# A change to a kernel

A Trainium2 kernel in raw Bass. Each change is traced through the code before it is run; then its result is given, and at the end why.

## The kernel

This version passes the check below. Parts that the changes do not touch are left out, as marked.

~~~python
from contextlib import ExitStack
import concourse.bass as bass
from concourse import mybir
F32 = mybir.dt.float32
F32R = mybir.dt.float32r
F16 = mybir.dt.float16
I32 = mybir.dt.int32
ALU = mybir.AluOpType
ACT = mybir.ActivationFunctionType
AX = mybir.AxisListType
N = 1250
D = 1024
# ... lines 13 to 21 left out
RPAD = 10240
# ... lines 23 to 35 left out
        self.h, self.step, self.n, self.at, self.total = h, step, 0, {}, 0
    def tick(self, *key):
        self.n += self.step
        self.at[key] = self.n
        return self.h, self.step
    def __call__(self, *key):
        return self.h, self.at[key] if Signal.counted else self.at.get(key, 0)
    def now(self):
        return self.h, self.n
# ... lines 45 to 49 left out
        self.turn, self.holds = 0, [None] * 8
    def take(self, *key, n=8, b=None):
        if b is None:
            b = self.turn % n
            self.turn += 1
        self.of[key], self.former[key], self.holds[b] = b, self.holds[b], key
        return self.tiles[b]
    def empty(self, *key):
        return self.out[self.former[key]] if Signal.counted else self.out[None]
    def at(self, *key):
        return self.tiles[self.of.get(key, 0)]
    def taken_out(self, signal, *key):
        h, step = signal.tick("bank", *key)
        self.out[key] = signal.now()
        return h, step
class Waits:
    def __init__(self, e):
        self.e, self.seen = e, {}
    def wait_ge(self, h, v):
        if v > self.seen.get(h, 0):
            self.seen[h] = v
            self.e.wait_ge(h, v)
class Rehearsal:
    def op(self, *a, **k):
        return self
    wait_ge = then_inc = dma_start = indirect_dma_start = matmul = transpose = activation = mul = memset = op
    affine_select = iota = tensor_copy = tensor_tensor = tensor_scalar = scalar_tensor_tensor = tensor_reduce = op
    reciprocal = bn_stats = bn_aggr = op
def dedupe_groups(t0, n):
    return [list(range(g, min(g + 4, t0 + n))) for g in range(t0, t0 + n, 4)]
DUP0 = [(ts, slice(17 * q, 17 * q + 17) if ts[-1] == 17 * q + 16 else None)
        for q in range(10) for ts in dedupe_groups(17 * q, 17)]
DUP1 = [(ts, slice(34 * q, 34 * q + 34) if ts[-1] == 34 * q + 33 else None)
        for q in range(5) for ts in dedupe_groups(34 * q, 34)]
def program(nc, x, xt, src, dst, ety, w0, b0, ws0, wn0, bb0, ws1, wn1, bb1, rmsw, wdown, wl, wr, att, wup, wupt,
            wrel, root, bias, wgate, bgate, out):
    ctx = ExitStack()
    with ctx:
        def at(name, shape, dt, kb):
            return nc.alloc_sbuf_tensor_at(name, shape, dt, offset=BASE + int(kb * KB))
        def dram(name, shape, dt=F32):
            return nc.dram_tensor(name, shape, dt, kind="Internal").ap()
        T0 = [dram(f"T0_{i}", (TPAD, N)) for i in range(3)]
        TR = dram("TR", (RPAD, N))
        EM = dram("EM", (TPAD, N * 4))
        X1 = dram("X1", (N, D))
        X2 = dram("X2", (N, D))
        HD = dram("HD", (N, D))
        ZD = dram("ZD", (N, D))
        BD = dram("BD", (N, N))
        XW = dram("XW", (2, 8, 128, N))
        WW = dram("WW", (2, 8, 128, 2, 2, 128))
        GD = dram("GD", (128, 2, N))
        XL = dram("XL", (N, 256))
        XR = dram("XR", (N, 256))
        signals = []
        def steps(name):
            s = Signal(ctx.enter_context(nc.semaphore(name)))
            signals.append(s)
            return s
        def landed(name):
            s = Signal(ctx.enter_context(nc.semaphore(name)), 16)
            signals.append(s)
            return s
# ... lines 114 to 120 stand in the diff
        w_in, t_out = [landed(f"w_in{i}") for i in range(2)], [landed(f"t_out{i}") for i in range(5)]
        t_in, h_in = [landed(f"t_in{i}") for i in range(5)], [landed(f"h_in{i}") for i in range(NL)]
        z_in, x2_out = [landed(f"z_in{i}") for i in range(NZ)], [landed(f"x2_out{i}") for i in range(NZ)]
        wd_in, xl_out, ed_out = landed("wd_in"), landed("xl_out"), landed("ed_out")
        w2_in, wut_in = [landed(f"w2_in{i}") for i in range(3)], landed("wut_in")
        xw_out, ww_out = [landed(f"xw_out{i}") for i in range(3)], [landed(f"ww_out{i}") for i in range(2)]
        rows_in, em_put = [landed(f"rows_in{i}") for i in range(2)], landed("em_put")
        em_in, bd_in = [landed(f"em_in{i}") for i in range(2)], [landed(f"bd_in{i}") for i in range(2)]
        wu_in, x2_in, bg_in, acc_in = landed("wu_in"), landed("x2_in"), landed("bg_in"), landed("acc_in")
        ws_in, gd_out, gd_in = [landed(f"ws_in{i}") for i in range(6)], landed("gd_out"), landed("gd_in")
        tr_in, w3_in = [landed(f"tr_in{i}") for i in range(NA)], [landed(f"w3_in{i}") for i in range(3)]
        xs_in, out_put = [landed(f"xs_in{i}") for i in range(3)], [landed(f"out_put{i}") for i in range(8)]
        psum = Banks([ctx.enter_context(nc.psum_tensor(f"ps{i}", [128, 512], F32)) for i in range(8)], P.h)
        ident = at("ident", [128, 128], F32, 0)
# ... lines 135 to 140 stand in the diff
        adr = at("adr", [EP, 2, ET], I32, 10.375)
        ef = at("ef", [EP, 3, ET], F32, 11.75)
        key = at("key", [EP, 2, ET], F32, 13.75)
        dup = at("dup", [EP, 2, ET], F32, 15.125)
        tt = [at(f"tt{i}", [128, 256], F32, 11.75 + i) for i in range(5)]
        trash_i = at("trash_i", [128, 2], I32, 17.5)
        trash = at("trash", [128, 2], F32, 17.53125)
        onesf = at("onesf", [128, 2], F32, 17.59375)
        rw = at("rw", [128, 8], F32, 17.625)
        brel = at("brel", [128, 8], F32, 17.65625)
        bg = at("bg", [128, 8], F32, 17.6875)
        ident16 = at("ident16", [128, 128], F16, 17.71875)
        deg = at("deg", [128, 10], F32, 17.96875)
        dis = at("dis", [128, 10], F32, 18.03125)
        dinv = at("dinv", [128, 10], F32, 18.09375)
        rms = at("rms", [128, 10], F32, 18.15625)
        t10 = at("t10", [128, 10], F32, 18.21875)
        mvb = at("mvb", [128, NT, 2], F32, 18.28125)
        rsd = at("rsd", [128, NT], F32, 18.375)
        vpe = at("vpe", [128, NT], F32, 18.4375)
        nmr = at("nmr", [128, NT], F32, 18.5)
        stb = at("stb", [128, NT, 4, 6], F32, 18.5625)
        onesb = at("onesb", [128, 128], F32R, 18.5625)
        O = 19.5
        eqj = at("eqj", [EP, 8, 125], F16, O + 186.25)
        wt = at("wt", [128, 8, D], F32, O + 40)
        xin = at("xin", [128, 8, N], F32, O + 72)
        yraw = at("yraw", [128, NT, D], F32, O)
        bp = at("bp", [128, NT, N], F32R, O + 137)
        slab = [at(f"slab{i}", [128, N], F32, O + 111.5 + 5 * i) for i in range(5)]
        dgj = at("dgj", [128, 2, 128], F32, O + 120)
        dgp = at("dgp", [128, 2, NT], F32, O + 121)
        yhi = at("yhi", [128, NT, D], F32R, O + 40)
        ylo = at("ylo", [128, NT, D], F32R, O + 80)
        xT = at("xT", [128, 8, N], F32, O)
        xtl = at("xtl", [128, 8, N], F32R, O)
        xth = at("xth", [128, 8, N], F32R, O + 39.25)
        am = at("am", [128, NT, N], F32R, O + 78.5)
        zt = [at(f"zt{i}", [128, D], F32, kb) for i, kb in enumerate((3, 11.75, O + 128, O + 132))]
        hhi = at("hhi", [128, NT, 256], F32R, O + 127.5)
        hlo = at("hlo", [128, NT, 256], F32R, O + 137.5)
        wb = [at(f"wb{i}", [128, 2, 8, 256], F32R, O + 147.5 + 16 * i) for i in range(2)]
        wp = [at(f"wp{i}", [128, 8, 128], F32, O + 179.5 + 4 * i) for i in range(2)]
        lt = [at(f"lt{i}", [128, D], F32, O + 163.5 + 4 * i) for i in range(NL)]
        zl = [at(f"zl{i}", [128, D], F32, kb) for i, kb in enumerate(
            (11.75, O + 147.5, O + 151.5, O + 155.5, O + 159.5, O + 179.5, O + 183.5))]
        t3 = [at("t31", [128, 256], F32, 1), at("t32", [128, 256], F32, 2), tt[4]]
        wd = at("wd", [128, 8, 256], F32, O + 127.5)
        wlr = at("wlr", [128, 2, 2, 256], F32, O + 135.5)
        xd = at("xd", [128, 2, N], F32, O + 94.5)
        wds = at("wds", [128, 2, 8, 256], F32R, O + 78.5)
        xlx = at("xlx", [128, NT, 4, 65], F32, O + 150)
        xrn = at("xrn", [128, NT, 256], F32, O + 160.25)
        atb = at("atb", [128, 256], F32, O + 171)
        zg = at("zg", [128, NT, 256], F32, O + 104.5)
        zh = at("zh", [128, NT, 256], F32, O + 114.5)
        ed = at("ed", [128, NT, 4], F32, O + 187.5)
        wraw2 = [at(f"wraw2{i}", [128, 8, 128], F32, O + 172.25 + 4 * i) for i in range(3)]
        whl2 = [at(f"whl2{i}", [128, 2, 8, 128], F32R, O + 78.5 + 8 * i) for i in range(3)]
        wut = at("wut", [128, 8, 256], F32, O + 104.5)
        wus = at("wus", [128, 2, 8, 256], F32R, O + 112.5)
        ones = at("ones", [128, 128], F32, 0.5)
        wmean = at("wmean", [128, 256], F32, 15.75)
        xw_t = [at(f"xw_t{i}", [128, 418], F32, 1 + 1.65625 * i) for i in range(3)]
# ... lines 205 to 209 left out
        eb = [at(f"eb{i}", [128, N, 4], F32, O + 19.75 * i) for i in range(2)]
        pb = [at(f"pb{i}", [128, N], F32, O + 40 + 4.90625 * i) for i in range(6)]
        pt = [at(f"pt{i}", [128, 4, 128], F32, O + 128 + 2 * i) for i in range(NPT)]
        gn = at("gn", [128, NT, 256], F32, O + 160.25)
        gT = at("gT", [128, 2, N], F32, O + 170.25)
# ... lines 215 to 217 left out
        nb = [at(f"nb{i}", [128, N], F32, 1 + 5 * i) for i in range(2)]
# ... lines 219 to 224 left out
        acc = at("acc", [128, 8, N], F32, O + 121)
# ... lines 226 to 231 left out
        rsb = at("rsb", [128, N], F32, O + 182.75)
# ... lines 233 to 254 left out
        def tensor(pe):
# ... lines 256 to 265 left out
            def equal_keys(n, ts):
                ps = psum.take("eq", n, ts[0], n=5)
                w.wait_ge(*V("key"))
                w.wait_ge(*G("const"))
                w.wait_ge(*psum.empty("eq", n, ts[0]))
                for m, t in enumerate(ts):
                    i = pe.matmul(ps[0:EP, 125 * m:125 * m + 125], key[:, n, t:t + 1].broadcast_to([EP, EP]),
# ... lines 273 to 419 left out
            for g, (i, h) in enumerate(heads):
                r, s = ROWS[i], (4 * i + h) % 6
                if h < 3:
                    w.wait_ge(*G("weighed", i, h))
# ... lines 424 to 469 left out
            for h in range(2):
                if h == 0:
                    for g in range(3):
# ... lines 473 to 475 left out
                        for m, i in enumerate(groups_of(g)):
                            r = ROWS[i]
                            ins = pe.matmul(ps[:, 128 * m:128 * m + r], rsd[0:r, i:i + 1].broadcast_to([r, 128]),
# ... lines 479 to 573 left out
        def vector(dve):
# ... lines 575 to 577 left out
                w.wait_ge(*V.now())
                dve.bn_aggr(mvb[0:r, i, :], stb[0:r, i, 0:n, :].rearrange("p a b -> p (a b)")).then_inc(*V.tick())
            w.wait_ge(*edges("edges"))
            dve.tensor_copy(ef[:, :, :], ei[:, :, :]).then_inc(*V.tick("ef"))
            w.wait_ge(*G("const"))
            dve.tensor_copy(trash[:, :], trash_i[:, :]).then_inc(*V.tick())
            dve.tensor_copy(ident16[:, :], ident[:, :]).then_inc(*V.tick())
            w.wait_ge(*V("ef"))
            dve.scalar_tensor_tensor(out=key[:, 0, :], in0=ef[:, 1, :], scalar=float(N), in1=ef[:, 0, :],
                                     op0=ALU.mult, op1=ALU.add).then_inc(*V.tick())
            dve.scalar_tensor_tensor(out=key[:, 1, :], in0=ef[:, 2, :], scalar=float(N), in1=ef[:, 0, :],
                                     op0=ALU.mult, op1=ALU.add).then_inc(*V.tick())
            w.wait_ge(*V.now())
            dve.scalar_tensor_tensor(out=key[:, 1, :], in0=key[:, 1, :], scalar=float(N), in1=ef[:, 1, :],
                                     op0=ALU.mult, op1=ALU.add).then_inc(*V.tick("key"))
            eq_turn = [0]
            def equal_keys(n, ts, whole):
                w.wait_ge(*P("eq", n, ts[0]))
                w.wait_ge(*V("key"))
                ps = psum.at("eq", n, ts[0])
                for m, t in enumerate(ts):
                    pv, j = ps[0:EP, 125 * m:125 * m + 125], eq_turn[0] % 8
                    eq_turn[0] += 2
                    w.wait_ge(V.h, max(V.n - 6, 0))
                    dve.tensor_scalar(out=eqj[:, j, :], in0=pv, scalar1=key[:, n, t:t + 1], scalar2=0.0, op0=ALU.is_equal,
                                      op1=ALU.add, accum_out=cnt[:, n, t:t + 1]).then_inc(*V.tick())
                    s = psum.taken_out(V, "eq", n, ts[0]) if t == ts[-1] else V.tick()
                    dve.scalar_tensor_tensor(out=eqj[:, j + 1, :], in0=pv, scalar=key[:, n, t:t + 1], in1=lmask[0:EP, 0:125],
                                             op0=ALU.is_equal, op1=ALU.mult, accum_out=dup[:, n, t:t + 1]).then_inc(*s)
                if whole is None:
                    return
                s = whole
                w.wait_ge(*V.now())
                dve.tensor_scalar(out=dup[:, n, s], in0=dup[:, n, s], scalar1=1.0, scalar2=None, op0=ALU.min).then_inc(*V.tick())
                dve.tensor_scalar(out=ef[:, n, s], in0=key[:, n, s], scalar1=trash[0:EP, n:n + 1], scalar2=-1.0,
                                  op0=ALU.subtract, op1=ALU.mult).then_inc(*V.tick())
                w.wait_ge(*V.now())
                dve.tensor_tensor(ef[:, n, s], ef[:, n, s], dup[:, n, s], ALU.mult).then_inc(*V.tick())
                w.wait_ge(*V.now())
                dve.tensor_tensor(adr[:, n, s], ef[:, n, s], key[:, n, s], ALU.add).then_inc(*V.tick("adr", n, ts[-1]))
            def project(n):
                i, j = n // 2, n % 2
                r, c = ROWS[i], slice(512 * j, 512 * j + 512)
                w.wait_ge(*P("y", n))
                w.wait_ge(*b_in("b0"))
                dve.tensor_tensor(yraw[0:r, i, c], psum.at("y", n)[0:r, :], bc[0:r, c], ALU.add).then_inc(
                    *psum.taken_out(V, "y", n))
            for ts, whole in DUP0:
                equal_keys(0, ts, whole)
            dve.memset(mvb[:, :, :], 1.0).then_inc(*V.tick())
            more = iter(DUP1)
            for n in range(16):
                project(n)
                for ts, whole in [g for _, g in zip(range(3), more)]:
                    equal_keys(1, ts, whole)
            for ts, whole in more:
                equal_keys(1, ts, whole)
            dve.tensor_copy(onesb[:, :], onesf[:, 0:1].broadcast_to([128, 128])).then_inc(*V.tick("onesb"))
            dve.memset(deg[:, :], 1.0).then_inc(*V.tick())
            for k in range(NT):
                r = ROWS[k]
                s0, s1, s2 = (slab[(3 * k + n) % 5] for n in range(3))
                w.wait_ge(*slab_in[3 * k % 5](3 * k))
                w.wait_ge(*slab_in[(3 * k + 1) % 5](3 * k + 1))
# ... lines 642 to 647 stand in the diff
                blk = bp[0:r, k, 128 * k:128 * k + r]
                dve.tensor_tensor(blk, blk.bitcast(F32), ident[0:r, 0:r], ALU.add).then_inc(*V.tick("bp", k))
                if k == 0:
                    for n in range(16, 20):
                        project(n)
            w.wait_ge(*V.now())
            dve.memset(dgp[:, :, :], 0.0).then_inc(*V.tick())
            w.wait_ge(*P("rowsum"))
            for i in range(NT):
                m = 0
                for c, (c0, cn) in enumerate(CH):
                    lo, hi = max(128 * i, c0), min(128 * i + ROWS[i], c0 + cn)
                    if lo < hi:
                        w.wait_ge(*V.now())
                        dve.scalar_tensor_tensor(
                            out=dgj[:, m, 0:hi - lo], in0=psum.at("rowsum", c)[:, lo - c0:hi - c0], scalar=1.0,
                            in1=ident[:, lo - 128 * i:hi - 128 * i], op0=ALU.mult, op1=ALU.mult,
                            accum_out=dgp[:, m, i:i + 1]).then_inc(*V.tick())
                        m += 1
            for c in range(3):
                psum.out["rowsum", c] = V.now()
            w.wait_ge(*V.now())
            dve.tensor_tensor(dgp[:, 0, :], dgp[:, 0, :], dgp[:, 1, :], ALU.add).then_inc(*V.tick())
            w.wait_ge(*V.now())
            dve.tensor_copy(deg[:, 0:9], dgp[:, 0, 0:9]).then_inc(*V.tick())
            dve.tensor_copy(deg[0:98, 9:10], dgp[0:98, 0, 9:10]).then_inc(*V.tick("deg"))
            rsqrt(dve, w, dis[:, :], deg[:, :], t10[:, :], "dis")
            w.wait_ge(*V("rsqrt", "dis"))
            for j in range(2):
                c = slice(512 * j, 512 * j + 512)
                for i in range(NT):
                    r = ROWS[i]
                    w.wait_ge(*A("yhi", i, j))
                    dve.scalar_tensor_tensor(out=ylo[0:r, i, c], in0=yraw[0:r, i, c], scalar=dis[0:r, i:i + 1],
                                             in1=yhi[0:r, i, c].bitcast(F32), op0=ALU.mult,
                                             op1=ALU.subtract).then_inc(*V.tick("y", i, j))
            w.wait_ge(*V("bp", 9))
            dve.tensor_scalar(out=dinv[:, 0:9], in0=dinv[:, 0:9], scalar1=1.0, scalar2=None, op0=ALU.max).then_inc(*V.tick())
            dve.tensor_scalar(out=dinv[0:98, 9:10], in0=dinv[0:98, 9:10], scalar1=1.0, scalar2=None,
                              op0=ALU.max).then_inc(*V.tick())
            w.wait_ge(*V.now())
            dve.reciprocal(dinv[:, 0:9], dinv[:, 0:9]).then_inc(*V.tick())
            dve.reciprocal(dinv[0:98, 9:10], dinv[0:98, 9:10]).then_inc(*V.tick("dinv"))
            def turned_rows(stage, i):
                r = ROWS[i]
                for h in range(2):
                    pv = four(psum.at(stage, i, h), r)
                    s = (slice(None), slice(4 * h, 4 * h + 4), slice(128 * i, 128 * i + r))
                    w.wait_ge(*A(stage, i, h))
                    t = psum.taken_out(V, stage, i, h)
                    V.at[stage, i] = V.n
                    dve.tensor_tensor(xtl[s], pv, xth[s].bitcast(F32), ALU.subtract).then_inc(*t)
            for i in range(NT):
                r, a = ROWS[i], i % NX
                w.wait_ge(*x_in[a](i))
                for j in range(2):
                    c = slice(512 * j, 512 * j + 512)
                    w.wait_ge(*P("z", i, j))
                    dve.scalar_tensor_tensor(out=zt[a][0:r, c], in0=psum.at("z", i, j)[0:r, :], scalar=dis[0:r, i:i + 1],
                                             in1=zt[a][0:r, c], op0=ALU.mult, op1=ALU.add).then_inc(
                        *psum.taken_out(V, "z", i, j))
                    w.wait_ge(*V.now())
                    dve.bn_stats(stb[0:r, i, j, :], zt[a][0:r, c]).then_inc(*V.tick())
# ... lines 711 to 819 left out
            for i in range(NT):
                turned_rows("x2T", i)
                if i == 3:
                    w.wait_ge(*wd_in("atb"))
                    w.wait_ge(*P("so", 1, 3, 9))
                    dve.tensor_tensor(wd[:, :, :], wd[:, :, :], rw[:, :, None].broadcast_to([128, 8, 256]),
# ... lines 826 to 871 left out
            dve.tensor_tensor(wut[:, :, :], wut[:, :, :], wmean[:, None, :].broadcast_to([128, 8, 256]),
# ... lines 873 to 889 left out
            for b in range(ET // NB):
# ... lines 891 to 899 left out
                dve.tensor_tensor(zl_, zr_, atb[0:EP, None, :].broadcast_to([EP, NB, 256]), ALU.mult).then_inc(*V.tick())
# ... lines 901 to 918 left out
            def normalise(i):
# ... lines 920 to 928 left out
                dve.tensor_tensor(gn[0:r, i, :].rearrange("p (h d) -> p h d", h=4), pv[:, :, 0:64],
                                  rd[0:r, a, :, None].broadcast_to([r, 4, 64]), ALU.mult).then_inc(*t)
# ... lines 931 to 1030 left out
            for n, (h, rel) in enumerate(HALVES):
# ... lines 1032 to 1046 left out
                for o in range(8):
                    s = 8 * n + o
                    for c, (o0, cn) in enumerate(HC[h]):
# ... lines 1050 to 1057 left out
                        if rel == 0:
                            w.wait_ge(*bg_in("bg"))
                            w.wait_ge(*G("root", 8 * h + o))
# ... lines 1061 to 1084 left out
            for h in range(2):
# ... lines 1086 to 1092 left out
                for o in range(8):
                    s = 8 * (16 + h) + o
                    xa = xs[(8 * h + o) % 3]
                    for c, (o0, cn) in enumerate(HC[h]):
# ... lines 1097 to 1101 left out
                        w.wait_ge(*G("xs", h, o))
# ... lines 1103 to 1126 left out
        def scalar(act):
# ... lines 1128 to 1284 left out
            w.wait_ge(*em_fill("em"))
            for i in range(NT):
                r, a0 = ROWS[i], 128 * i * (N + 1)
                w.wait_ge(*V("ed", i))
                act.dma_start(diag[a0:a0 + (r - 1) * (N + 1) + 1:N + 1, :], ed[0:r, i, :]).then_inc(*ed_out.tick("last"))
# ... lines 1290 to 1408 left out
            def load_g(h):
                u = HW[h]
                w.wait_ge(*G("graw", h))
# ... lines 1412 to 1421 left out
                    high3(8 * n + o + 2)
                    if n == 15 and o == 2:
                        load_g(0)
                    if n < 15 and o < 5:
                        load_counts(n + 1, 2 * o)
                        load_counts(n + 1, 2 * o + 1)
            def to_rows(i):
                r, to = ROWS[i], on[i % 2] if i < 5 else on_end[i - 5]
                for j in range(2):
                    w.wait_ge(*P("out", i, j))
                    if i < 5:
                        if i >= 2:
                            w.wait_ge(*out_put[i % 2](i - 2))
                    else:
                        w.wait_ge(*V("r", 1, 1))
                    t = psum.taken_out(A, "out", i, j)
                    A.at["out", i, j] = A.n
                    act.activation(to[0:r, 512 * j:512 * j + 512], psum.at("out", i, j)[0:r, :], ACT.Copy).then_inc(*t)
            def put_out(i0, i1):
                root_of(rsd[:, i0:i1], vpe[:, i0:i1], V("vpe", "rs4", i0), "rs4", i0)
                for i in range(i0, i1):
                    if i % 2:
                        r, to = ROWS[i], on[i % 2] if i < 5 else on_end[i - 5]
                        w.wait_ge(*V("rs4", i0))
                        w.wait_ge(*A.now())
                        act.activation(to[0:r, :], to[0:r, :], ACT.Identity, scale=rsd[0:r, i:i + 1],
                                       bias=nmr[0:r, i:i + 1]).then_inc(*A.tick("outn", i))
            for h in range(2):
                w.wait_ge(*(V("u") if h == 0 else V("r", 0, 1)))
                w.wait_ge(*(P("wm", 15, 7, 1) if h == 0 else P("x3", 0, 7, 1)))
                for c, (o0, cn) in enumerate(HC[h]):
                    for f in range(8):
                        copy(mh[:, f, o0:o0 + cn], acc[:, f, 640 * h + o0:640 * h + o0 + cn], "mh", 16 + h, f, c)
                if h:
                    load_g(1)
                for o in range(8):
                    if 8 * (16 + h) + o + 2 < 144:
                        high3(8 * (16 + h) + o + 2)
                    for c, (o0, cn) in enumerate(HC[h]):
                        q = (2 * 8 * (16 + h) + 2 * o + c) % 3
                        n = 16 * h + 2 * o + c
                        w.wait_ge(*(V("r", n - 3) if n >= 3 else V("u")))
                        act.activation(tmp[q][:, 0:cn], acc[:, o, 640 * h + o0:640 * h + o0 + cn], ACT.Tanh).then_inc(
                            *A.tick("tanh", h, o, c))
                    if h == 1 and 0 < o < 6:
                        to_rows(o - 1)
                        put_out(o - 1, o)
            for i0, i1 in ((5, 8), (8, 10)):
                for i in range(i0, i1):
                    to_rows(i)
                put_out(i0, i1)
        def gpsimd(pool):
            w = Waits(pool)
            pool.memset(zero[:, :], 0.0).then_inc(*G.tick("zero"))
            pool.memset(neg[:, :], NEG).then_inc(*G.tick("neg"))
            pool.memset(ident[:, :], 0.0).then_inc(*G.tick("ident"))
            pool.memset(lmask[:, :], 1.0).then_inc(*G.tick("lmask"))
            w.wait_ge(*G("ident"))
            pool.affine_select(out=ident[:, :], in_=ident[:, :], compare_op=ALU.not_equal, fill=1.0, base=0,
                               pattern=[[-1, 128]], channel_multiplier=1).then_inc(*G.tick())
            w.wait_ge(*G("lmask"))
            pool.affine_select(out=lmask[:, :], in_=lmask[:, :], compare_op=ALU.is_gt, fill=0.0, base=0,
                               pattern=[[-1, 128]], channel_multiplier=1).then_inc(*G.tick())
# ... lines 1485 to 1490 stand in the diff
                    out=flat, out_offset=bass.IndirectOffsetOnAxis(ap=adr[:, n, t:t + 1], axis=0),
                    in_=cnt[:, n, t:t + 1], in_offset=None, bounds_check=bound, oob_is_err=True, compute_op=ALU.add)
            for t, n in enumerate(ORDER):
                if n == 0:
                    w.wait_ge(*t0_fill0("t0"))
                else:
                    w.wait_ge(*paced[0]("t0", n))
                    w.wait_ge(*paced[1]("t0", n))
# ... lines 1499 to 1505 stand in the diff
                add_counts(TR, 1, t, RPAD * N - 1).then_inc(*tr_add.tick("last"))
            def put_logits(t):
                w.wait_ge(*V("ee", t // NB))
                w.wait_ge(*ed_out("last"))
                w.wait_ge(*em_put.now())
                pool.indirect_dma_start(
                    out=diag, out_offset=bass.IndirectOffsetOnAxis(ap=adr[:, 0, t:t + 1], axis=0),
                    in_=ee[:, t, :], in_offset=None, bounds_check=TPAD * N - 1, oob_is_err=True).then_inc(*em_put.tick("last"))
            w.wait_ge(*xl_out("last"))
            for t in range(ET):
                a, m = (t // NB) % 2, t % NB
                if t // NB >= 2:
                    w.wait_ge(*V("ee", t // NB - 2))
                for to, table, row in ((gl, XL, 0), (gr, XR, 1)):
                    pool.indirect_dma_start(
                        out=to[a][:, m, :], out_offset=None, in_=table,
                        in_offset=bass.IndirectOffsetOnAxis(ap=ei[:, row, t:t + 1], axis=0)).then_inc(
                        *rows_in[a].tick(t // NB))
                if t >= LAG:
                    put_logits(t - LAG)
            for t in range(ET - LAG, ET):
                put_logits(t)
            for i, h in heads:
                if h < 3:
                    r, a, n = ROWS[i], i % 2, (4 * i + h) % 6
                    w.wait_ge(*A("exp", i, h))
                    w.wait_ge(*bd_in[a](i))
                    pool.tensor_tensor(pb[n][0:r, :], pb[n][0:r, :], nb[a][0:r, :], ALU.mult).then_inc(*G.tick("weighed", i, h))
            for n in range(16):
                if n == 0:
                    w.wait_ge(*P("s9"))
                    w.wait_ge(*V("s9"))
                    w.wait_ge(*A("s9"))
                if n == 2:
                    w.wait_ge(*P("z3", 9, 1))
                if n >= 6:
                    w.wait_ge(*P("root", n - 6, HC[(n - 6) // 8][1][0]))
                pool.dma_start(ws[n % 6][:, :, :, :], WW[0, n % 8]).then_inc(*ws_in[n % 6].tick("root", n))
            for n in range(16):
                h, o = n // 8, n % 8
                av = acc[:, o, 640 * h:640 * h + HW[h]]
                w.wait_ge(*V("root", n))
                w.wait_ge(*A("rsb"))
                pool.tensor_tensor(av, av, rsb[:, 640 * h:640 * h + HW[h]], ALU.mult).then_inc(*G.tick("root", n))
            def load_g(h):
                w.wait_ge(*gd_in("gd", h))
                pool.tensor_tensor(graw[:, :, 0:HW[h]], graw[:, :, 0:HW[h]],
                                   rsb[:, None, 640 * h:640 * h + HW[h]].broadcast_to([128, 2, HW[h]]), ALU.mult).then_inc(
                    *G.tick("graw", h))
            def load_gate(h, o):
                n = 8 * h + o
                if n < 2:
                    w.wait_ge(*P("wm", 15, 7, 1))
                    w.wait_ge(*V("u"))
                else:
                    w.wait_ge(*P("zg", (n - 2) // 8, (n - 2) % 8, 1))
                pool.dma_start(gw[o % 2][:, :, :, :], WW[1, o]).then_inc(*ws_in[o % 2].tick("gate", h, o))
                u, xa = HW[h], xs[n % 3]
                w.wait_ge(*xs_in[n % 3](n))
                pool.tensor_tensor(xa[:, 0:u], xa[:, 0:u], rsb[:, 640 * h:640 * h + u], ALU.mult).then_inc(*G.tick("xs", h, o))
            load_g(0)
            for h in range(2):
                load_gate(h, 0)
                load_gate(h, 1)
                if h:
                    load_g(1)
                for o in range(6):
                    load_gate(h, o + 2)
# ... lines 1574 to 1582 stand in the diff
                sp.dma_start(ei[:, n, :], a.rearrange("(p t) -> p t", t=ET)).then_inc(*edges.tick("edges"))
            w.wait_ge(*G("zero"))
            fill(T0[0], zero, 0, TPAD).then_inc(*t0_fill0.tick("t0"))
            for n in range(36):
                s = paced[n % 2]
                w.wait_ge(*s.now())
                if n < 20:
                    i, c = 1 + n // 10, n % 10
                    fill(T0[i], zero, 128 * c, 128 * c + 128).then_inc(*s.tick("t0", i))
                else:
# ... lines 1593 to 1598 stand in the diff
                if u >= 5:
                    w.wait_ge(*V("slab1" if (u - 5) % 3 == 1 else "slab02", (u - 5) // 3))
                elif u == 0:
                    w.wait_ge(*P("y", 15))
                sp.dma_start(slab[u % 5][0:ROWS[k], :], T0[n][128 * k:128 * k + ROWS[k], :]).then_inc(*slab_in[u % 5].tick(u))
            w.wait_ge(*V("bp", 9))
            for k in range(NT):
# ... lines 1606 to 1613 stand in the diff
                if i > 0 and i + 3 < NT:
# ... lines 1615 to 1622 stand in the diff
                    a = w_turn[0] % 2
                    if w_turn[0] < 2:
                        w.wait_ge(*P("am", 9, 2))
                        w.wait_ge(*bd_out("bd"))
                    else:
                        w.wait_ge(*V("wp", w_turn[0] - 2))
                    sp.dma_start(wp[a][:, :, :], sage_weights[layer][n][2 * q + m]).then_inc(*w_in[a].tick(w_turn[0]))
                    w_turn[0] += 1
            def load_h(i):
                a = i % NL
                if i < NL:
                    w.wait_ge(*P("so", 0, 3, 9))
                else:
                    w.wait_ge(*P("hT", i - NL, 1))
                for s in t_out:
                    w.wait_ge(s.h, s.at.get(("hd", i), 0))
                sp.dma_start(lt[a][0:ROWS[i], :], HD[128 * i:128 * i + ROWS[i], :]).then_inc(*h_in[a].tick(i))
            def x1_for(q, i):
                r, cq = ROWS[i], slice(256 * q, 256 * q + 256)
                if q == 3 and i == 0:
                    for m in range(NZ):
                        rm = ROWS[m]
                        if m == 0:
                            for a in range(4):
                                w.wait_ge(*t_out[a]("z", 2, 5 + a))
                                w.wait_ge(*V("stats", 2, 5 + a))
                        elif m <= 4:
                            w.wait_ge(*P("hn", 1, 3, 9))
                        else:
                            w.wait_ge(*V("wb", 1, 1, 3))
                        for p in range(3):
                            w.wait_ge(*t_out[(NT * p + m) % 5]("z", p, m))
                        sp.dma_start(zl[m][0:rm, 0:768], ZD[128 * m:128 * m + rm, 0:768]).then_inc(*z_in[m].tick())
                        sp.dma_start(zl[m][0:rm, 768:1024], X1[128 * m:128 * m + rm, 768:1024]).then_inc(*z_in[m].tick("x1", m))
                if q == 3 and i < NZ:
                    return
                n = NT * q + i
                if q < 3:
                    a = n % 5
                    if n >= 5:
                        w.wait_ge(*t_out[a]("z", (n - 5) // NT, (n - 5) % NT))
                        w.wait_ge(*V("stats", (n - 5) // NT, (n - 5) % NT))
                    else:
                        w.wait_ge(*t_out[a]("h", 35 + n))
                    o = tt[a][0:r, :]
                else:
# ... lines 1669 to 1675 stand in the diff
                    o = t3[i - NZ][0:r, :]
                sp.dma_start(o, X1[128 * i:128 * i + r, cq]).then_inc(*t_in[a].tick(q, i))
            load_weights(0, 0, 0)
            for s in x1_out:
                w.wait_ge(*s("last"))
            w.wait_ge(*P("am", 1, 2))
            bias_rows(bb0).then_inc(*b_in.tick("bb0"))
# ... lines 1683 to 1690 stand in the diff
                        fill(EM, neg, 128 * c, 128 * c + 128).then_inc(*em_fill.tick())
                    if i == 3 and q < 3:
                        load_weights(0, 0, q + 1)
                if q < 3:
                    load_weights(0, 1, q + 1)
            fill(EM, neg, 1152, 1280).then_inc(*em_fill.tick("em"))
            load_weights(1, 0, 0)
            w.wait_ge(*psum.out["so", 0, 3, 9] if Signal.counted else V.now())
            bias_rows(bb1).then_inc(*b_in.tick("bb1"))
            for i in range(NL):
                load_h(i)
            for i in range(NL, NT):
                load_h(i)
            load_weights(1, 1, 0)
            for q in range(4):
                for i in range(NT):
                    x1_for(q, i)
                    if i == 3 and q < 3:
                        load_weights(1, 0, q + 1)
                if q < 3:
                    load_weights(1, 1, q + 1)
            for s in t_in:
                s.at["last",] = s.n
            sp.dma_start(rw[:, :], rmsw.rearrange("(k p) -> p k", p=128), allow_slow_non_contiguous=True).then_inc(*wd_in.tick())
            w.wait_ge(*P("so", 1, 3, 9))
            sp.dma_start(wd[:, :, :], wdown.rearrange("(k p) n -> p k n", p=128)).then_inc(*wd_in.tick())
            sp.dma_start(wlr[:, 0, :, :], wl.rearrange("(k p) n -> p k n", p=128)).then_inc(*wd_in.tick())
            sp.dma_start(wlr[:, 1, :, :], wr.rearrange("(k p) n -> p k n", p=128)).then_inc(*wd_in.tick())
            sp.dma_start(atb[:, :], att.rearrange("h d -> (h d)").rearrange("(a n) -> a n", a=1).broadcast_to(
                [128, 256])).then_inc(*wd_in.tick("atb"))
            for i in range(NT - NZ):
                n = i + NZ
                w.wait_ge(*P("x2T", i, 1))
                w.wait_ge(*x2_out[i](i))
                for p in range(3):
                    w.wait_ge(*t_out[(NT * p + n) % 5]("z", p, n))
                w.wait_ge(*t_out[n - NZ + 2]("z", 3, n))
                sp.dma_start(zl[i][0:ROWS[n], :], ZD[128 * n:128 * n + ROWS[n], :]).then_inc(*z_in[i].tick("z", n))
            def load2(n):
                if n >= 3:
                    w.wait_ge(*V("w2", n - 3))
                sp.dma_start(wraw2[n % 3][:, :, :], tiles2[n]).then_inc(*w2_in[n % 3].tick(n))
            w.wait_ge(*V("ed", 9))
            w.wait_ge(*P("xlr", 9))
            for s in x2_out:
                w.wait_ge(*s("last"))
            sp.dma_start(wut[:, :, :], wupt).then_inc(*wut_in.tick("wut"))
            for n in range(16):
                load2(n)
            def load_logits(i):
                r, a = ROWS[i], i % 2
                if i >= 2:
                    w.wait_ge(*A("exp", i - 2, 3))
                sp.dma_start(eb[a][0:r, :, :], EM[128 * i:128 * i + r, :].rearrange("p (s h) -> p s h", h=4)).then_inc(
                    *em_in[a].tick(i))
            def load_counts_of(i):
                r, a = ROWS[i], i % 2
                if i >= 2:
                    w.wait_ge(*G("weighed", i - 2, 2))
                    w.wait_ge(*V("weighed", i - 2, 3))
                sp.dma_start(nb[a][0:r, :], BD[128 * i:128 * i + r, :]).then_inc(*bd_in[a].tick(i))
            w.wait_ge(*P("s8"))
            w.wait_ge(*V("s8"))
# ... lines 1754 to 1761 left out
            sp.dma_start(wu[:, :, :], wup.rearrange("(k p) n -> p k n", p=128)).then_inc(*wu_in.tick("wu"))
# ... lines 1763 to 1767 left out
            def load_tr(n, k):
# ... lines 1769 to 1772 left out
                sp.dma_start(ar[u % NA][0:rk, 0:c], TR[rel * N + 128 * k:rel * N + 128 * k + rk, 640 * h:640 * h + c]).then_inc(
                    *tr_in[u % NA].tick(u))
            def load3(s):
                if s < 144:
                    if s >= 3:
                        w.wait_ge(*V("w3", s - 3))
                    sp.dma_start(wraw[s % 3][:, :, :], tiles3[s]).then_inc(*w3_in[s % 3].tick(s))
            w.wait_ge(*A("exp", 8, 3))
            for i in range(NT):
                if i == 4:
                    w.wait_ge(*A("exp", 9, 3))
                sp.dma_start(z3[i][0:ROWS[i], :], X2[128 * i:128 * i + ROWS[i], :]).then_inc(*x2_in.tick("x2"))
# ... lines 1785 to 1787 left out
            sp.dma_start(brel[:, :], bias.rearrange("(k p) -> p k", p=128), allow_slow_non_contiguous=True).then_inc(*bg_in.tick())
            sp.dma_start(bg[:, :], bgate.rearrange("(k p) -> p k", p=128), allow_slow_non_contiguous=True).then_inc(*bg_in.tick("bg"))
            sp.dma_start(acc[:, :, :], XW[0].rearrange("o p n -> p o n")).then_inc(*acc_in.tick("root"))
# ... lines 1791 to 1795 left out
            sp.dma_start(GD, gT[:, :, :]).then_inc(*gd_out.tick("gd"))
# ... lines 1797 to 1800 left out
            def load_g(h):
# ... lines 1802 to 1804 left out
                sp.dma_start(graw[:, :, 0:HW[h]], GD[:, :, 640 * h:640 * h + HW[h]]).then_inc(*gd_in.tick("gd", h))
# ... lines 1806 to 1813 left out
            def load_xs(h, o):
# ... lines 1815 to 1819 left out
                sp.dma_start(xs[n % 3][:, 0:HW[h]], XW[1, o, :, 640 * h:640 * h + HW[h]]).then_inc(*xs_in[n % 3].tick(n))
            def put_out(i0, i1):
                for i in range(i0, i1):
                    r, to = ROWS[i], on[i % 2] if i < 5 else on_end[i - 5]
                    w.wait_ge(*(A("outn", i) if i % 2 else V("out", i)))
                    sp.dma_start(out[128 * i:128 * i + r, :], to[0:r, :]).then_inc(*out_put[i % 2 if i < 5 else i - 2].tick(i))
# ... lines 1826 to 1869 left out
def kernel(**inputs):
# ... lines 1871 to 1875 left out
    for name in _INS:
# ... lines 1877 to 1884 left out
        args.append(nc.dram_tensor(f"in_{name}", a.shape, mybir.dt.from_np(a.dtype), kind="ExternalInput").ap())
    args.append(nc.dram_tensor("out_0", (N, D), F32, kind="ExternalOutput").ap())
# ... lines 1887 to 1889 left out
~~~

## The check

Each version is built for the chip and then run in the instruction-level simulator with its race detector on. The run must end, and the outputs must be finite and agree with the reference within bounds. A version can fail by a data race, a semaphore race, a deadlock, NaN or inf, wrong values, a read of memory that it has not written, or a refusal by the build. The simulator fills memory that was never written with NaN and refuses most reads of bytes that still belong to an earlier tile.

## Change 1, to the kernel above

~~~diff
--- before.py
+++ after.py
@@ -114,7 +114,7 @@
         P, V, A, G = steps("tensor_done"), steps("vector_done"), steps("scalar_done"), steps("gpsimd_done")
         edges, t0_fill0, b_in = landed("edges"), landed("t0_fill0"), landed("b_in")
         paced = [landed(f"paced{i}") for i in range(2)]
-        tr_fill, em_fill = landed("tr_fill"), landed("em_fill")
+        tr_fill, em_fill = [landed(f"tr_fill{i}") for i in range(2)], landed("em_fill")
         t0_add, tr_add = [landed(f"t0_add{i}") for i in range(3)], landed("tr_add")
         slab_in, bd_out = [landed(f"slab_in{i}") for i in range(5)], landed("bd_out")
         x_in, x1_out = [landed(f"x_in{i}") for i in range(NX)], [landed(f"x1_out{i}") for i in range(NX)]
@@ -135,6 +135,7 @@
         lmask = at("lmask", [128, 128], F32, 0.5)
         zero = at("zero", [128, 250], F32, 1)
         neg = at("neg", [128, 250], F32, 2)
+        zero_w = at("zero_w", [128, N], F32, 19.5 + 137 + 43.9453125)
         bc = at("bc", [128, D], F32, 3)
         ei = at("ei", [EP, 3, ET], I32, 7)
         cnt = at("cnt", [EP, 2, ET], F32, 9)
@@ -642,6 +643,9 @@
                 dve.tensor_tensor(s0[0:r, :], s0[0:r, :], s1[0:r, :], ALU.add).then_inc(*V.tick("slab1", k))
                 w.wait_ge(*V.now())
                 w.wait_ge(*slab_in[(3 * k + 2) % 5](3 * k + 2))
+                if k == 9:
+                    for f in tr_fill:
+                        w.wait_ge(*f("tr"))
                 dve.scalar_tensor_tensor(out=bp[0:r, k, :], in0=s0[0:r, :], scalar=1.0, in1=s2[0:r, :], op0=ALU.mult,
                                          op1=ALU.add, accum_out=dinv[0:r, k:k + 1]).then_inc(*V.tick("slab02", k))
                 w.wait_ge(*V.now())
@@ -1485,6 +1489,7 @@
             pool.iota(trash_i[:, 0:1], pattern=[[0, 1]], base=N * N, channel_multiplier=1).then_inc(*G.tick())
             pool.iota(trash_i[:, 1:2], pattern=[[0, 1]], base=NREL * N * N, channel_multiplier=1).then_inc(*G.tick())
             pool.memset(onesf[:, :], 1.0).then_inc(*G.tick("const"))
+            pool.memset(zero_w[:, :], 0.0).then_inc(*G.tick("zero_w"))
             def add_counts(table, n, t, bound):
                 flat = table.rearrange("a b -> (a b)").rearrange("(c d) -> c d", d=1)
                 return pool.indirect_dma_start(
@@ -1499,7 +1504,8 @@
                 w.wait_ge(*t0_add[n].now())
                 w.wait_ge(*V("adr", 0, t // 17 * 17 + 16))
                 add_counts(T0[n], 0, t, TPAD * N - 1).then_inc(*t0_add[n].tick("last"))
-            w.wait_ge(*tr_fill("tr"))
+            for f in tr_fill:
+                w.wait_ge(*f("tr"))
             for t in range(ET):
                 w.wait_ge(*tr_add.now())
                 w.wait_ge(*V("adr", 1, t // 34 * 34 + 33))
@@ -1574,9 +1580,10 @@
         def sync(sp):
             w = Waits(sp)
             def fill(table, value, r0, r1):
-                n = (r1 - r0) // 128 * (table.shape[1] // 250)
-                return sp.dma_start(table[r0:r1, :].rearrange("(p a) (b f) -> p (a b) f", p=128, f=250),
-                                    value[:, None, :].broadcast_to([128, n, 250]), allow_slow_non_contiguous=False)
+                u = value.shape[1]
+                n = (r1 - r0) // 128 * (table.shape[1] // u)
+                return sp.dma_start(table[r0:r1, :].rearrange("(p a) (b f) -> p (a b) f", p=128, f=u),
+                                    value[:, None, :].broadcast_to([128, n, u]), allow_slow_non_contiguous=False)
             def bias_rows(v):
                 return sp.dma_start(bc[:, :], v.rearrange("(a n) -> a n", a=1).broadcast_to([128, D]))
             for n, a in enumerate((src, dst, ety)):
@@ -1593,6 +1600,11 @@
                     k, to, of = (n - 20) // 2, (xin, wt)[n % 2], (xt, w0)[n % 2]
                     sp.dma_start(to[:, k, :], of[:, k, :]).then_inc(*s.tick("w0"))
             bias_rows(b0).then_inc(*b_in.tick("b0"))
+            w.wait_ge(*G("zero_w"))
+            for c in range(16):
+                f = tr_fill[c % 2]
+                w.wait_ge(*f.now())
+                fill(TR, zero_w, 640 * c, 640 * c + 640).then_inc(*f.tick("tr"))
             for u in range(30):
                 k, n = u // 3, u % 3
                 w.wait_ge(*t0_add[n]("last"))
@@ -1606,8 +1618,6 @@
                 sp.dma_start(BD[128 * k:128 * k + ROWS[k], :], bp[0:ROWS[k], k, :].bitcast(F32)).then_inc(*bd_out.tick("bd"))
             def load_x(i):
                 sp.dma_start(zt[i % NX][0:ROWS[i], :], x[128 * i:128 * i + ROWS[i], :]).then_inc(*x_in[i % NX].tick(i))
-            def zero_counts(c):
-                fill(TR, zero, 640 * c, 640 * c + 640).then_inc(*tr_fill.tick("tr"))
             for i in range(NX):
                 load_x(i)
             for i in range(NT):
@@ -1615,8 +1625,6 @@
                     w.wait_ge(*P("xT", i - 1, 1))
                     w.wait_ge(*x1_out[(i - 1) % NX](i - 1))
                     load_x(i + 3)
-                if i < 7:
-                    zero_counts(i)
             w_turn = [0]
             def load_weights(layer, n, q):
                 for m in range(2):
@@ -1669,7 +1677,6 @@
                     a = i - NZ + 2
                     if i == NZ:
                         w.wait_ge(*em_fill("em"))
-                        w.wait_ge(*tr_fill("tr"))
                         for b in range(5):
                             w.wait_ge(*t_out[b]("z", 2, 5 + b))
                             w.wait_ge(*V("stats", 2, 5 + b))
@@ -1683,8 +1690,6 @@
             load_weights(0, 1, 0)
             for q in range(4):
                 for i in range(NT):
-                    if q == 0 and i < 9:
-                        zero_counts(7 + i)
                     if q > 0 and i in (1, 4, 7):
                         c = 3 * q - 3 + i // 3
                         w.wait_ge(*G("neg"))
~~~

### Trace

1. The hunks in order.
 - `tr_fill` goes from one DMA semaphore to a list of two.
 - `zero_w` is new: [128, 1250] F32 at 19.5 + 137 + 43.9453125 KiB.
 - Vector: at `k == 9` it waits for both `tr_fill` before writing `bp[0:r, 9, :]`.
 - Gpsimd: a memset of `zero_w` with tick "zero_w" after "const"; the wait before the TR adds becomes two waits.
 - `fill` takes its width from `value.shape[1]` instead of 250.
 - Sync: 16 TR fills from `zero_w` now precede the slab loads; `zero_counts` and its two groups of calls (7 and 9) go.
 - The `tr_fill` wait at `i == NZ` in `x1_for` goes.

2. Address of `zero_w`. 156.5 KiB is 160256 B, and 43.9453125 KiB is 45000 B, so it starts at 205256 B past BASE. `bp` starts at 160256 B and its row k is 5000 B, so row 9 covers 45000 to 50000 within it. `zero_w` is 5000 B and is exactly `bp` row 9, ending at 210256 B. The start divides by 4. `eqj` starts at (19.5 + 186.25) KiB = 210688 B, past the end. Total space does not grow, since `bp` and `eqj` already reach there.

3. Does any other early tile cover those bytes while `zero_w` lives? `yraw` ends at O+40, `wt` at O+72, and `xin` at about O+111.06. The last slab ends at O+136.4, and `dgp` lies near O+121. `zero_w` is O+180.95 to O+185.83. The tiles printed there are `wp` (O+179.5 to O+187.5), `zl[5]`, `zl[6]` and `rsb`, all of later stages. `wp` loads wait for `P("am", 9, 2)` and `bd_out("bd")`, so they come after `bp` row 9 has been used. Some declarations are left out; the printed ones leave the range free.

4. Who writes `zero_w` before its first read? `pool.memset(zero_w[:, :], 0.0).then_inc(*G.tick("zero_w"))` does, over all 128 partitions. Sync has `w.wait_ge(*G("zero_w"))` before the loop. The tick is attached to the memset, and G counts by name, so "const" keeps its value and later keys shift together. SBUF memset on GpSimd is legal, and the pool code after it does not touch `zero_w`.

5. Does `bp` row 9 get overwritten while DMAs still read zeros? For k = 0, `out=bp[0:r, 0, :]` ends at 5000 B; for k = 8 it covers 40000 to 45000, adjacent but disjoint. At k = 9 the wait on `f("tr")` for both semaphores stands directly before the `scalar_tensor_tensor`. Each list member receives 8 DMAs (c = 0, 2, ..., 14 and c = 1, 3, ..., 15), hence 128 at the end. `at["tr"]` is overwritten on each tick and ends at 128 after the rehearsal. The Trainium skill's DMA page says the full increment means that the data has landed, so both reads and writes are finished. The memset itself precedes the DMAs through the G wait, giving a chain to the vector write. The write then covers partitions 0 to 97 only; partitions 98 to 127 keep zeros, and the printed reads of row 9 use `ROWS[9]` = 98.

6. Can one semaphore be met by different DMAs? c = 0: `f.now()` is 0, issue, 16. c = 1: the other semaphore, 0 to 16. c = 2: wait 16 on the first, issue, 32. c = 15: wait 112 on the second, issue, 128. At most one DMA per semaphore is in flight, so a wait of 112 or 128 cannot be satisfied by a mixture. This matches the skill's warning about two DMAs in flight sharing one semaphore. The consumers wait only for the final 128.

7. Shapes of `fill`. TR: u = 1250, n = 640 // 128 * (1250 // 1250) = 5. The table side is [640, 1250] with p=128, a=5, b=1, f=1250, hence [128, 5, 1250]; the source is [128, 5, 1250] by a step-0 middle dimension. Merging `(a b)` has b = 1 and steps of 1250, so it is regular. Rows 640c to 640c+640 for c = 15 end at 10240 = RPAD. Partition is dim 0 on the SBUF side. T0: u = 250, first fill n = 10 * 5 = 50, as before. EM: u = 250, n = 1 * 20, as before. A repeated source is allowed and the destination names each element once. `value.shape` is a field of the tensor handle.

8. Could the earlier fills close a cycle? Sync needs only "zero_w" for them, and pool issues that memset after the iotas and before any wait on sync. Pool then waits for T0 fills, which sync issued before. Pool's T0 adds need `V("adr", 0, ...)`, which needs the edge loads and tensor's "eq", no TR fill. `project(n)` needs `b0`, issued before the TR loop. Sync's slab loads wait for `t0_add` and `P("y", 15)`. Vector at k = 9 waits for fills that sit ahead of slab u = 0 on sync, so they are issued already. Pool's TR adds wait for `tr_fill` and `V("adr", 1, ...)`; the latter ticks come before the k loop in the vector stream. Every edge points backward.

9. The removed wait at `i == NZ`. It protected the 1 KiB area: `t3[0]` at 1 KiB is loaded over `zero`, which TR fills formerly read. Who reads `zero` now? Only the T0 fills. Fill 0 is awaited by pool before its adds, and T0[1], T0[2] via `paced` before theirs; sync awaits `t0_add[n]("last")` before the slab loads, far ahead of `x1_for`. `t3[1]` at 2 KiB covers `neg`, and `em_fill("em")` still stands. Tiles such as `xw_t` at 1 KiB see `zero` retired earlier than before, not later.

10. Does TR have full content before the adds? Pool waits for both members at 128, thus all 10240 rows are zero before `add_counts(TR, 1, t, ...)`; the adds remain paced by `tr_add.now()`. Readers of TR in `load_tr` have their waits among left-out lines, unchanged by the diff.

11. Names and budget. `tr_fill` is used as a single Signal nowhere in the printed result; pool, vector and sync all iterate or index it. One semaphore more keeps the printed set near 110, below the 256 on the core, of which some are reserved. In sync, the local `f` does not collide with the keyword `f=u`.

12. Weighing. No fault follows from the printed lines. The riskiest new access is the vector write of `bp[0:98, 9, :]` over the source of the TR fills; the two waits on `f("tr")` at `k == 9`, at 128 each, close it. A residual risk lies in left-out tiles or an early user of that range. The forecast is that the version passes.

Verdict before the run: it passes the check (chance of passing: 90 in 100).

### Result

The version was refused by the build.

~~~text
AssertionError: SBUF tensor zero_w_53 offset=221768 not aligned to 32
  line 1892, in kernel: program(nc, *args)
  line 138, in program: zero_w = at("zero_w", [128, N], F32, 19.5 + 137 + 43.9453125)
  line 89, in at: return nc.alloc_sbuf_tensor_at(name, shape, dt, offset=BASE + int(kb * KB))
~~~

## Trying a fix

The message refuses `zero_w` because its offset, 221768, is not a multiple of 32. Change 1's new line gives 19.5 + 137 + 43.9453125 KiB, which is 160256 + 45000 = 205256 B, so `BASE` is 16512, itself a multiple of 32. But 205256 leaves 8 over 32, since `bp` rows are 5000 B and row 9 need not start aligned; step 2 tested division by 4 only. A repair needs a 32-byte start that does not reach back into `bp` row 8, which vector writes before its wait at `k == 9`. The next such start is 205280, or 43.96875 KiB past `bp`. The 5000 B then end at 210280, below `eqj` at 210688. Rounding down to 205248 would overlap row 8. The other new lines allocate no tile.

~~~diff
--- before.py
+++ after.py
@@ -136,5 +136,5 @@
         zero = at("zero", [128, 250], F32, 1)
         neg = at("neg", [128, 250], F32, 2)
-        zero_w = at("zero_w", [128, N], F32, 19.5 + 137 + 43.9453125)
+        zero_w = at("zero_w", [128, N], F32, 19.5 + 137 + 43.96875)
         bc = at("bc", [128, D], F32, 3)
         ei = at("ei", [EP, 3, ET], I32, 7)
~~~

The offset becomes 16512 + 205280 = 221792, which is 32 times 6931. Row 8 of `bp` ends at 205256, before the tile, and the row 9 write still waits for both `tr_fill` at 128. The new risk is the 24 bytes past the end of `bp`: printed tiles leave them free at that stage, and a left-out one likely does too. A second fault hidden by the build refusal is possible but not visible in the printed order. Chance of passing: 88 in 100.

The patched version passed the check.

The run confirms that the moved tile builds and that the version passes the check; it was not run on a chip. The patch cures the fault for the check, keeps all of the change, and adds no wait. It gives up the exact fit on `bp` row 9: the last 24 B lie past `bp`. That left-out tiles leave them free was a guess, labelled "likely". The printed placements show no other to mend.

## Why change 1 failed

The rule that decides the case is the builder's placement granularity, and it comes from the message. The Trainium skill's SBUF page asks only for a start at a multiple of the element size, 4 B here, so the builder's check is the stricter one. The other printed placements all use whole 32 B units, and `BASE` is itself a multiple of 32, so those tiles meet the check.

On a chip. The build refuses this version, so no program exists and nothing reaches a chip.

The trace in hindsight. Step 2 tested the alignment of the start only with "The start divides by 4". Element alignment was assumed to be the only condition for an explicitly placed tensor, and the builder's placement granularity was not tested.

The printed declarations give a strong hint. Their KiB offsets are multiples of 1/32 KiB, which is 32 B: 17.53125, 17.65625, `1.65625 * i`, `4.90625 * i`. Even `trash_i`, with 8 B per partition, is followed at a distance of 32 B. The new 43.9453125 is 1406.25 such units, the odd one out.

Step 3's list of later tiles also omits `wraw2[2]`, at O+180.25 to O+184.25, which overlaps `zero_w`. It is loaded only after `V("ed", 9)`, so this adds no fault. Step 11's figure "near 110" cannot be recounted, because `NX`, `NZ`, `NL` and `NA` are not printed.

The patched version passed with the synchronisation lines of the change as they were.

To carry over. When a change adds a tensor with `alloc_sbuf_tensor_at`, compute BASE plus the offset in bytes and divide by 32; alignment to the element size is not enough for this builder. Take special care when the offset was derived from another tensor's row size, such as 5000 B.
